# A change to a kernel

A Trainium2 kernel in Tile for eight cores. Each change is traced through the code before it is run; then its result is given, and at the end why.

## The inputs

From the reference program:

~~~python
kernel_name = 'mk_adj_preln_d2_adj_r2_103d2d'
_drawn_inputs = setup_float32
def setup_float32(seed: int=0):
    np.random.seed(seed)
    _w = jnp.asarray
    def _rec_inputs():
        import jax
        import jax.numpy as jnp
        _gk = jax.random.key(0)
        x = -0.000929 + 1 * jax.random.normal(jax.random.fold_in(_gk, 1), (4096, 128), jnp.float32)
        _w = (1.0 + jnp.arange(4096, dtype=jnp.float32)) ** (-0.5)
        _w = _w / _w.mean()
        _pij = jnp.clip(0.000976562 * _w[:, None] * _w[None, :], 0.0, 1.0)
        _a = jax.random.uniform(jax.random.fold_in(_gk, 2), (4096, 4096)) < _pij
        _a = jnp.logical_or(_a, jnp.eye(4096, dtype=bool))
        _af = _a.astype(jnp.float32)
        adj = _af
        return (x, adj)
    x, adj = _rec_inputs()
    def _L0_gnn_setup():
        import jax, jax.numpy as jnp
        import numpy as np
        N = 4096
        D = 128
        EDGE_P = 0.005
        key = jax.random.key(0)
        kx, ka, kb = jax.random.split(key, 3)
        x = jax.random.normal(kx, (N, D), dtype=jnp.float32)
        adj = (jax.random.uniform(ka, (N, N)) < EDGE_P).astype(jnp.float32)
        adj = jnp.maximum(adj, jnp.eye(N, dtype=jnp.float32))
        beta = jax.random.uniform(kb, (1,), dtype=jnp.float32)
        return {'x': x, 'adj': adj, 'beta': beta}
    _L0_gnn_all = _L0_gnn_setup()
    _L0_gnn_in = {k: v for k, v in _L0_gnn_all.items() if k in ('beta',)}
    del _L0_gnn_all
    def _L1_gnn_setup():
        import jax, jax.numpy as jnp
        import numpy as np
        key = jax.random.key(0)
        k1, k2, k3, k4 = jax.random.split(key, 4)
        n, in_dim, out_dim = (8192, 128, 128)
        h = jax.random.normal(k1, (n, in_dim), dtype=jnp.float32)
        adj = jax.random.uniform(k2, (n, n), dtype=jnp.float32)
        W_self = jax.random.normal(k3, (in_dim, out_dim), dtype=jnp.float32) * (1.0 / np.sqrt(in_dim))
        W_neigh = jax.random.normal(k4, (in_dim, out_dim), dtype=jnp.float32) * (1.0 / np.sqrt(in_dim))
        return {'h': h, 'adj': adj, 'W_self': W_self, 'W_neigh': W_neigh}
    _L1_gnn_all = _L1_gnn_setup()
    _L1_gnn_in = {k: v for k, v in _L1_gnn_all.items() if k in ('W_self', 'W_neigh')}
    del _L1_gnn_all
    return {'x': x, 'adj': adj, 'L0_gnn_beta': _L0_gnn_in['beta'], 'L1_gnn_W_self': _L1_gnn_in['W_self'], 'L1_gnn_W_neigh': _L1_gnn_in['W_neigh']}
def setup_float32(seed=0):
    import zlib
    import numpy as np
    out = dict(_drawn_inputs(seed))
    spreads = {}
    factors = {}
    for name, (base, spread) in spreads.items():
        noise = np.random.default_rng([zlib.crc32(name.encode()), seed]).standard_normal(out[name].shape)
        drawn = base * np.exp(spread * noise) if base else spread * noise
        out[name] = jnp.asarray(drawn.astype(out[name].dtype))
    for name, factor in factors.items():
        out[name] = (out[name] * factor).astype(out[name].dtype)
    return out
def setup_inputs():
    return {k: jnp.asarray(v).astype(jnp.bfloat16) for k, v in setup_float32(0).items()}
~~~

## The kernel

This version passes the check below.

~~~python
from concourse import mybir
import concourse.bass as bass
from concourse.masks import make_identity
A = mybir.ActivationFunctionType
O = mybir.AluOpType
BF = mybir.dt.bfloat16
F32 = mybir.dt.float32
def input_shard_spec():
    return {}
def kernel(tc, ins, outs):
    nc = tc.nc
    x, adj, beta = ins["x"], ins["adj"], ins["L0_gnn_beta"]
    wself, wneigh = ins["L1_gnn_W_self"], ins["L1_gnn_W_neigh"]
    out = outs[0]
    groups = [list(range(8))]
    pid = nc.sync.partition_id()
    xv = x.rearrange("(kq r b j two) d -> kq r j b (two d)", kq=4, r=8, b=2, j=32, two=2)
    av = adj.rearrange("(kp r b j two) (kq c) -> b two kq r j kp c", kp=4, r=8, b=2, j=32, two=2, kq=4)
    ov = out.rearrange("(kq r b j two) d -> b kq j r (two d)", kq=4, r=8, b=2, j=32, two=2)
    with tc.sbuf_pool(name="const", bufs=1) as cp, \
            tc.sbuf_pool(name="work", bufs=2) as wp, \
            tc.sbuf_pool(name="ee", bufs=3) as ep, \
            tc.psum_pool(name="psS", bufs=2) as psS, \
            tc.psum_pool(name="psA", bufs=2) as psA, \
            tc.psum_pool(name="psT", bufs=2) as psT:
        xo = cp.tile([128, 4, 128], BF, name="xo")
        for kq in range(4):
            nc.sync.dma_start(
                out=xo[kq * 32:(kq + 1) * 32].rearrange("p (b t) d -> p b (t d)", b=2),
                in_=xv[kq, bass.ds(pid, 1)].rearrange("r j b e -> (r j) b e"))
        ident = cp.tile([128, 128], BF, name="ident")
        make_identity(nc, ident[:])
        ws = cp.tile([128, 128], BF, name="ws")
        wn = cp.tile([128, 128], BF, name="wn")
        bt = cp.tile([128, 1], BF, name="bt")
        nc.scalar.dma_start(out=bt[:], in_=beta[:].partition_broadcast(128))
        nc.scalar.dma_start(out=ws[:], in_=wself[:, :])
        nc.scalar.dma_start(out=wn[:], in_=wneigh[:, :])
        btf = cp.tile([128, 1], F32, name="btf")
        nc.vector.tensor_copy(btf[:], bt[:])
        araw = [cp.tile([128, 4, 1024], BF, name=f"araw{s}") for s in range(4)]
        aT = [cp.tile([128, 16, 128, 2], BF, name=f"aT{s}") for s in range(4)]
        for s in range(4):
            for kq in range(4):
                nc.sync.dma_start(
                    out=araw[s][kq * 32:(kq + 1) * 32],
                    in_=av[s // 2, s % 2, kq, bass.ds(pid, 1)].rearrange("r j kp c -> (r j) kp c"))
        mine_h = cp.tile([128, 4, 130], BF, name="mine_h")
        mine_t = cp.tile([128, 512], BF, name="mine_t")
        hq = cp.tile([128, 512], BF, name="hq")
        every_h = cp.tile([128, 8, 4, 130], BF, name="every_h")
        every_t = cp.tile([128, 8, 512], BF, name="every_t")
        mine_g = [cp.tile([128, 130], BF, name=f"mine_g{s}") for s in range(4)]
        every_g = [cp.tile([128, 8, 130], BF, name=f"every_g{s}") for s in range(4)]
        mine_f = [cp.tile([128, 2, 128], BF, name=f"mine_f{b}") for b in range(2)]
        every_f = [cp.tile([128, 8, 256], BF, name=f"every_f{b}") for b in range(2)]
        nc.gpsimd.memset(mine_h[:, :, 128:130], 1.0)
        for s in range(4):
            nc.gpsimd.memset(mine_g[s][:, 128:130], 1.0)
        neghalf = cp.tile([128, 8], F32, name="neghalf")
        nc.gpsimd.memset(neghalf[:], -0.5)
        with tc.collective(replica_groups=groups, sems=8,
                           shared_outs=[every_h[:], every_t[:]] + [g[:] for g in every_g]
                           + [f[:] for f in every_f]) as cc:
            st = cp.tile([128, 4, 6], F32, name="st")
            mv = cp.tile([128, 4, 2], F32, name="mv")
            z0 = cp.tile([128, 4, 128], BF, name="z0")
            sq = cp.tile([128, 4, 128], BF, name="sq")
            vs = cp.tile([128, 8], F32, name="vs")
            s2 = cp.tile([128, 4], F32, name="s2")
            pw = cp.tile([128, 8], F32, name="pw")
            for s in range(4):
                nc.vector.bn_stats(st[:, s, :], xo[:, s, :])
                nc.vector.bn_aggr(mv[:, s, :], st[:, s, :])
                nc.vector.tensor_scalar(z0[:, s, :], xo[:, s, :], mv[:, s, 0:1], 0.0, op0=O.subtract, op1=O.max)
                nc.scalar.activation(sq[:, s, :], z0[:, s, :], A.Square, accum_out=s2[:, s:s + 1])
            nc.vector.tensor_scalar(vs[:, 0:4], mv[:, :, 1], 1e-5, None, op0=O.add)
            nc.vector.scalar_tensor_tensor(vs[:, 4:8], vs[:, 0:4], 1e-7, s2[:], op0=O.mult, op1=O.add)
            nc.gpsimd.tensor_tensor(pw[:], vs[:], neghalf[:], op=O.pow)
            hn = cp.tile([128, 4, 128], BF, name="hn")
            tp = psT.tile([128, 512], BF, name="tp", tag="misc")
            for s in range(4):
                nc.vector.tensor_scalar(hn[:, s, :], z0[:, s, :], pw[:, 4 + s:5 + s], None, op0=O.mult)
                nc.tensor.transpose(tp[:, s * 128:(s + 1) * 128], hn[:, s, :], ident[:])
            nc.vector.tensor_copy(mine_t[:], tp[:])
            nc.scalar.activation(hq[:], tp[:], A.Copy, scale=btf[:, 0:1])
            cc.remote_dma_broadcast_einops(every_t[:], mine_t[:], remote_sem=cc.sems[0], repeat="R p f -> S p R f")
            cc.wait_inc(cc.sems[0], 16, acquire=[every_t[:]])
            for s in range(4):
                nc.vector.tensor_scalar(mine_h[:, s, 0:128], z0[:, s, :], pw[:, s:s + 1], None, op0=O.mult)
            cc.remote_dma_broadcast_einops(every_h[:], mine_h[:], remote_sem=cc.sems[1], repeat="R p s f -> S p R s f")
            cc.wait_inc(cc.sems[1], 16, acquire=[every_h[:]])
            base = [cp.tile([128, 128], F32, name=f"base{s}") for s in range(4)]
            for s in range(4):
                nc.vector.transpose(
                    aT[s][:].rearrange("p m q t -> p m (q t)").bitcast(F32).rearrange("p m (kp j) -> p kp m j", j=32),
                    araw[s][:].bitcast(F32).rearrange("p kp (m c) -> p kp m c", c=32))
                acc = psA.tile([128, 129], F32, name="acc", tag="acc")
                for c in range(4):
                    sp = psS.tile([128, 4, 2, 128], F32, name="sp", tag="sp")
                    for mm in range(4):
                        m = c * 4 + mm
                        for par in range(2):
                            kt = m * 2 + par
                            r, sl = kt // 4, kt % 4
                            nc.tensor.matmul(sp[:, mm, par, :], every_t[:, r, sl * 128:(sl + 1) * 128],
                                             hq[:, s * 128:(s + 1) * 128], start=True, stop=True)
                    e = ep.tile([128, 4, 128, 2], BF, name="e", tag="e")
                    nc.scalar.activation(e[:].rearrange("p m q t -> p m t q"), sp[:], A.Exp)
                    pt = ep.tile([128, 4, 128, 2], BF, name="pt", tag="pt")
                    nc.vector.tensor_tensor(pt[:], e[:], aT[s][:, c * 4:(c + 1) * 4], op=O.mult)
                    for mm in range(4):
                        m = c * 4 + mm
                        for par in range(2):
                            kt = m * 2 + par
                            r, sl = kt // 4, kt % 4
                            nc.tensor.matmul(acc[:], pt[:, mm, :, par], every_h[:, r, sl, 0:129],
                                             start=(kt == 0), stop=(kt == 31))
                ri = wp.tile([128, 1], F32, name="ri", tag="ri")
                nc.vector.reciprocal(ri[:], acc[:, 128:129])
                x1 = wp.tile([128, 128], F32, name="x1", tag="x1")
                nc.vector.scalar_tensor_tensor(x1[:], acc[:, 0:128], ri[:, 0:1], xo[:, s, :], op0=O.mult, op1=O.add)
                st1 = wp.tile([128, 6], F32, name="st1", tag="st1")
                mv1 = wp.tile([128, 2], F32, name="mv1", tag="mv1")
                nc.vector.bn_stats(st1[:], x1[:])
                nc.vector.bn_aggr(mv1[:], st1[:])
                z1 = wp.tile([128, 128], BF, name="z1", tag="z1")
                nc.vector.tensor_scalar(z1[:], x1[:], mv1[:, 0:1], 0.0, op0=O.subtract, op1=O.max)
                v1 = wp.tile([128, 1], F32, name="v1", tag="v1")
                rs = wp.tile([128, 1], F32, name="rs", tag="rs")
                nc.vector.tensor_scalar(v1[:], mv1[:, 1:2], 1e-5, None, op0=O.add)
                nc.gpsimd.tensor_tensor(rs[:], v1[:], neghalf[:, 0:1], op=O.pow)
                tp1 = psT.tile([128, 128], BF, name="tp1", tag="misc")
                nc.tensor.transpose(tp1[:], z1[:], ident[:])
                z1t = wp.tile([128, 128], BF, name="z1t", tag="z1t")
                nc.vector.tensor_copy(z1t[:], tp1[:])
                gp = psT.tile([128, 256], F32, name="gp", tag="misc")
                nc.tensor.matmul(gp[:, 0:128], z1t[:], wn[:], start=True, stop=True)
                nc.tensor.matmul(gp[:, 128:256], z1t[:], ws[:], start=True, stop=True)
                nc.vector.tensor_scalar(mine_g[s][:, 0:128], gp[:, 0:128], rs[:, 0:1], None, op0=O.mult)
                cc.remote_dma_broadcast_einops(every_g[s][:], mine_g[s][:], remote_sem=cc.sems[2 + s],
                                               repeat="R p f -> S p R f")
                cc.wait_inc(cc.sems[2 + s], 16, acquire=[every_g[s][:]])
                nc.vector.scalar_tensor_tensor(base[s][:], gp[:, 128:256], rs[:, 0:1], x1[:], op0=O.mult, op1=O.add)
            a2 = [psS.tile([128, 2, 512], F32, name="a2", tag="sp") for _ in range(2)]
            for sl in range(4):
                for s in range(4):
                    for r in range(8):
                        kt = r * 4 + sl
                        nc.tensor.matmul(a2[s // 2][:, s % 2, 0:129], aT[s][:, kt // 2, :, kt % 2],
                                         every_g[sl][:, r, 0:129], start=(sl == 0 and r == 0),
                                         stop=(sl == 3 and r == 7))
            for s in range(4):
                rd = wp.tile([128, 1], F32, name="rd", tag="rd")
                ap = a2[s // 2][:, s % 2, :]
                nc.vector.tensor_scalar(rd[:], ap[:, 128:129], 1.0, None, op0=O.max)
                nc.vector.reciprocal(rd[:], rd[:])
                nc.vector.scalar_tensor_tensor(mine_f[s // 2][:, s % 2, :], ap[:, 0:128], rd[:, 0:1], base[s][:],
                                               op0=O.mult, op1=O.add)
            for b in range(2):
                cc.remote_dma_broadcast_einops(every_f[b][:], mine_f[b][:].rearrange("p t d -> p (t d)"),
                                               remote_sem=cc.sems[6 + b], repeat="R p f -> S p R f")
                cc.wait_inc(cc.sems[6 + b], 16, acquire=[every_f[b][:]])
            for b in range(2):
                for kq in range(4):
                    nc.sync.dma_start(out=ov[b, kq], in_=every_f[b][kq * 32:(kq + 1) * 32])
~~~

## The check

Each version is built for the chip and then run in the instruction-level simulator with its race detector on. The run must end, and the outputs must be finite and agree with the reference within bounds. A version can fail by a data race, a semaphore race, a deadlock, NaN or inf, wrong values, a read of memory that it has not written, or a refusal by the build. The simulator fills memory that was never written with NaN and refuses most reads of bytes that still belong to an earlier tile. Tile gives a tile its slot at its first write; tiles of one tag take their slots in the order in which the code first writes them, while other ready work may be reordered; a deadlock over slots is found when the kernel is built.

## Change 1, to the kernel above

~~~diff
--- before.py
+++ after.py
@@ -3,8 +3,10 @@
 from concourse.masks import make_identity
 A = mybir.ActivationFunctionType
 O = mybir.AluOpType
+E = mybir.EngineType
 BF = mybir.dt.bfloat16
 F32 = mybir.dt.float32
+POOL_CHUNKS = (1, 4, 6, 9, 11)
 def input_shard_spec():
     return {}
 def kernel(tc, ins, outs):
@@ -14,111 +16,145 @@
     out = outs[0]
     groups = [list(range(8))]
     pid = nc.sync.partition_id()
-    xv = x.rearrange("(kq r b j two) d -> kq r j b (two d)", kq=4, r=8, b=2, j=32, two=2)
-    av = adj.rearrange("(kp r b j two) (kq c) -> b two kq r j kp c", kp=4, r=8, b=2, j=32, two=2, kq=4)
-    ov = out.rearrange("(kq r b j two) d -> b kq j r (two d)", kq=4, r=8, b=2, j=32, two=2)
+    xv = x.rearrange("(p r s) d -> r p s d", r=8, s=4)
+    av = adj.rearrange("(kp j r s) (kq c) -> s r kq j kp c", kp=4, j=32, r=8, s=4, kq=4)
+    ov = out.rearrange("(p r b t) d -> b p r (t d)", r=8, b=2, t=2)
     with tc.sbuf_pool(name="const", bufs=1) as cp, \
             tc.sbuf_pool(name="work", bufs=2) as wp, \
-            tc.sbuf_pool(name="ee", bufs=3) as ep, \
+            tc.sbuf_pool(name="ee", bufs=6) as ep, \
             tc.psum_pool(name="psS", bufs=2) as psS, \
-            tc.psum_pool(name="psA", bufs=2) as psA, \
-            tc.psum_pool(name="psT", bufs=2) as psT:
-        xo = cp.tile([128, 4, 128], BF, name="xo")
-        for kq in range(4):
-            nc.sync.dma_start(
-                out=xo[kq * 32:(kq + 1) * 32].rearrange("p (b t) d -> p b (t d)", b=2),
-                in_=xv[kq, bass.ds(pid, 1)].rearrange("r j b e -> (r j) b e"))
-        ident = cp.tile([128, 128], BF, name="ident")
-        make_identity(nc, ident[:])
-        ws = cp.tile([128, 128], BF, name="ws")
-        wn = cp.tile([128, 128], BF, name="wn")
-        bt = cp.tile([128, 1], BF, name="bt")
-        nc.scalar.dma_start(out=bt[:], in_=beta[:].partition_broadcast(128))
-        nc.scalar.dma_start(out=ws[:], in_=wself[:, :])
-        nc.scalar.dma_start(out=wn[:], in_=wneigh[:, :])
-        btf = cp.tile([128, 1], F32, name="btf")
-        nc.vector.tensor_copy(btf[:], bt[:])
-        araw = [cp.tile([128, 4, 1024], BF, name=f"araw{s}") for s in range(4)]
-        aT = [cp.tile([128, 16, 128, 2], BF, name=f"aT{s}") for s in range(4)]
-        for s in range(4):
-            for kq in range(4):
-                nc.sync.dma_start(
+            tc.psum_pool(name="psA", bufs=1) as psA, \
+            tc.psum_pool(name="psT", bufs=1) as psT, \
+            tc.psum_pool(name="psL", bufs=1) as psL:
+        def ct(shape, dt, name):
+            return cp.tile(shape, dt, name=name)
+        xo = ct([128, 4, 128], BF, "xo")
+        ident = ct([128, 128], BF, "ident")
+        ws, wn = ct([128, 128], BF, "ws"), ct([128, 128], BF, "wn")
+        bt, btf = ct([128, 1], BF, "bt"), ct([128, 1], F32, "btf")
+        araw = [ct([128, 4, 1024], BF, f"araw{s}") for s in range(4)]
+        aT = [ct([128, 2, 8, 128, 2], BF, f"aT{s}") for s in range(4)]
+        mine_h = ct([128, 4, 130], BF, "mine_h")
+        mine_t = [ct([128, 2, 128], BF, f"mine_t{b}") for b in range(2)]
+        hq = ct([128, 4, 128], BF, "hq")
+        every_h = ct([128, 8, 4, 130], BF, "every_h")
+        every_t = [ct([128, 8, 2, 128], BF, f"every_t{b}") for b in range(2)]
+        mine_g = [ct([128, 130], BF, f"mine_g{s}") for s in range(4)]
+        every_g = [ct([128, 8, 130], BF, f"every_g{s}") for s in range(4)]
+        mine_f = [ct([128, 2, 128], BF, f"mine_f{b}") for b in range(2)]
+        every_f = [ct([128, 8, 256], BF, f"every_f{b}") for b in range(2)]
+        st = ct([128, 4, 6], F32, "st")
+        mv = ct([128, 4, 2], F32, "mv")
+        z0 = ct([128, 4, 128], BF, "z0")
+        sq = ct([128, 4, 128], BF, "sq")
+        s2 = ct([128, 4], F32, "s2")
+        rn = ct([128, 4], F32, "rn")
+        rh = ct([128, 4], F32, "rh")
+        hn = ct([128, 4, 128], BF, "hn")
+        junk = ct([128, 512], BF, "junk")
+        je = ct([128, 1], F32, "je")
+        with tc.collective(replica_groups=groups, sems=9,
+                           shared_outs=[every_h[:]] + [t[:] for t in every_t] + [g[:] for g in every_g]
+                           + [f[:] for f in every_f]) as cc, \
+                tc.manual_schedule(engines={E.PE, E.Activation, E.DVE, E.Pool, E.SP}):
+            def bcast(dst, src, k, pat):
+                cc.remote_dma_broadcast_einops(dst[:], src[:], remote_sem=cc.sems[k], repeat=pat)
+                cc.wait_inc(cc.sems[k], 16, acquire=[dst[:]])
+            def load_adj(s):
+                return [nc.sync.dma_start(
                     out=araw[s][kq * 32:(kq + 1) * 32],
-                    in_=av[s // 2, s % 2, kq, bass.ds(pid, 1)].rearrange("r j kp c -> (r j) kp c"))
-        mine_h = cp.tile([128, 4, 130], BF, name="mine_h")
-        mine_t = cp.tile([128, 512], BF, name="mine_t")
-        hq = cp.tile([128, 512], BF, name="hq")
-        every_h = cp.tile([128, 8, 4, 130], BF, name="every_h")
-        every_t = cp.tile([128, 8, 512], BF, name="every_t")
-        mine_g = [cp.tile([128, 130], BF, name=f"mine_g{s}") for s in range(4)]
-        every_g = [cp.tile([128, 8, 130], BF, name=f"every_g{s}") for s in range(4)]
-        mine_f = [cp.tile([128, 2, 128], BF, name=f"mine_f{b}") for b in range(2)]
-        every_f = [cp.tile([128, 8, 256], BF, name=f"every_f{b}") for b in range(2)]
-        nc.gpsimd.memset(mine_h[:, :, 128:130], 1.0)
-        for s in range(4):
-            nc.gpsimd.memset(mine_g[s][:, 128:130], 1.0)
-        neghalf = cp.tile([128, 8], F32, name="neghalf")
-        nc.gpsimd.memset(neghalf[:], -0.5)
-        with tc.collective(replica_groups=groups, sems=8,
-                           shared_outs=[every_h[:], every_t[:]] + [g[:] for g in every_g]
-                           + [f[:] for f in every_f]) as cc:
-            st = cp.tile([128, 4, 6], F32, name="st")
-            mv = cp.tile([128, 4, 2], F32, name="mv")
-            z0 = cp.tile([128, 4, 128], BF, name="z0")
-            sq = cp.tile([128, 4, 128], BF, name="sq")
-            vs = cp.tile([128, 8], F32, name="vs")
-            s2 = cp.tile([128, 4], F32, name="s2")
-            pw = cp.tile([128, 8], F32, name="pw")
-            for s in range(4):
+                    in_=av[s, bass.ds(pid, 1), kq].rearrange("r j kp c -> (r j) kp c")) for kq in range(4)]
+            nc.scalar.dma_start(out=bt[:], in_=beta[:].partition_broadcast(128))
+            nc.sync.dma_start(out=xo[:], in_=xv[bass.ds(pid, 1)].rearrange("r p s d -> (r p) s d"))
+            load_adj(0)
+            make_identity(nc, ident[:])
+            nc.vector.memset(junk[:], 0.0)
+            nc.vector.memset(je[:], 0.0)
+            nc.scalar.activation(je[:], je[:], A.Exp)
+            nc.gpsimd.memset(mine_h[:, :, 128:130], 1.0)
+            for s in range(4):
+                nc.gpsimd.memset(mine_g[s][:, 128:130], 1.0)
+            nc.vector.tensor_copy(btf[:], bt[:])
+            warm = psS.tile([128, 2, 512], F32, name="warm", tag="sp")
+            for i in range(8):
+                nc.tensor.matmul(warm[:, i % 2, :], junk[:, 0:128], junk[:], start=True, stop=True)
+            def stats(s):
                 nc.vector.bn_stats(st[:, s, :], xo[:, s, :])
                 nc.vector.bn_aggr(mv[:, s, :], st[:, s, :])
                 nc.vector.tensor_scalar(z0[:, s, :], xo[:, s, :], mv[:, s, 0:1], 0.0, op0=O.subtract, op1=O.max)
                 nc.scalar.activation(sq[:, s, :], z0[:, s, :], A.Square, accum_out=s2[:, s:s + 1])
-            nc.vector.tensor_scalar(vs[:, 0:4], mv[:, :, 1], 1e-5, None, op0=O.add)
-            nc.vector.scalar_tensor_tensor(vs[:, 4:8], vs[:, 0:4], 1e-7, s2[:], op0=O.mult, op1=O.add)
-            nc.gpsimd.tensor_tensor(pw[:], vs[:], neghalf[:], op=O.pow)
-            hn = cp.tile([128, 4, 128], BF, name="hn")
-            tp = psT.tile([128, 512], BF, name="tp", tag="misc")
-            for s in range(4):
-                nc.vector.tensor_scalar(hn[:, s, :], z0[:, s, :], pw[:, 4 + s:5 + s], None, op0=O.mult)
-                nc.tensor.transpose(tp[:, s * 128:(s + 1) * 128], hn[:, s, :], ident[:])
-            nc.vector.tensor_copy(mine_t[:], tp[:])
-            nc.scalar.activation(hq[:], tp[:], A.Copy, scale=btf[:, 0:1])
-            cc.remote_dma_broadcast_einops(every_t[:], mine_t[:], remote_sem=cc.sems[0], repeat="R p f -> S p R f")
-            cc.wait_inc(cc.sems[0], 16, acquire=[every_t[:]])
-            for s in range(4):
-                nc.vector.tensor_scalar(mine_h[:, s, 0:128], z0[:, s, :], pw[:, s:s + 1], None, op0=O.mult)
-            cc.remote_dma_broadcast_einops(every_h[:], mine_h[:], remote_sem=cc.sems[1], repeat="R p s f -> S p R s f")
-            cc.wait_inc(cc.sems[1], 16, acquire=[every_h[:]])
-            base = [cp.tile([128, 128], F32, name=f"base{s}") for s in range(4)]
-            for s in range(4):
+            def normed(b):
+                sl = slice(2 * b, 2 * b + 2)
+                nc.vector.scalar_tensor_tensor(rn[:, sl], mv[:, sl, 1], 1e-7, s2[:, sl], op0=O.mult, op1=O.add)
+                nc.vector.tensor_scalar(rn[:, sl], rn[:, sl], 1e-12, -0.5, op0=O.add, op1=O.pow)
+                tp = psT.tile([128, 2, 128], BF, name="tp", tag="misc")
+                for t in range(2):
+                    s = 2 * b + t
+                    nc.vector.tensor_scalar(hn[:, s, :], z0[:, s, :], rn[:, s:s + 1], None, op0=O.mult)
+                    nc.tensor.transpose(tp[:, t], hn[:, s, :], ident[:])
+                nc.vector.tensor_copy(mine_t[b][:], tp[:])
+                last = nc.scalar.activation(hq[:, sl], tp[:], A.Copy, scale=btf[:, 0:1])
+                bcast(every_t[b], mine_t[b], b, "R p t f -> S p R t f")
+                return last
+            stats(0)
+            stats(1)
+            stats(2)
+            normed(0)
+            stats(3)
+            normed(1)
+            nc.vector.tensor_scalar(rh[:], mv[:, :, 1], 1e-5, -0.5, op0=O.add, op1=O.pow)
+            for s in range(4):
+                h_last = nc.vector.tensor_scalar(mine_h[:, s, 0:128], z0[:, s, :], rh[:, s:s + 1], None, op0=O.mult)
+            bcast(every_h, mine_h, 2, "R p s f -> S p R s f")
+            first = True
+            for s in range(1, 4):
+                for ins_ in load_adj(s):
+                    if first:
+                        tc.add_manual_dep(ins_.ins, h_last.ins.name, mybir.DependencyInfo(mybir.DependencyClass.Sync, mybir.DependencyReason.DATA), reason="order of loads")
+                        first = False
+                if s == 1:
+                    nc.sync.dma_start(out=wn[:], in_=wneigh[:, :])
+                    nc.sync.dma_start(out=ws[:], in_=wself[:, :])
+            def T(s, kp):
                 nc.vector.transpose(
-                    aT[s][:].rearrange("p m q t -> p m (q t)").bitcast(F32).rearrange("p m (kp j) -> p kp m j", j=32),
-                    araw[s][:].bitcast(F32).rearrange("p kp (m c) -> p kp m c", c=32))
-                acc = psA.tile([128, 129], F32, name="acc", tag="acc")
-                for c in range(4):
-                    sp = psS.tile([128, 4, 2, 128], F32, name="sp", tag="sp")
-                    for mm in range(4):
-                        m = c * 4 + mm
-                        for par in range(2):
-                            kt = m * 2 + par
-                            r, sl = kt // 4, kt % 4
-                            nc.tensor.matmul(sp[:, mm, par, :], every_t[:, r, sl * 128:(sl + 1) * 128],
-                                             hq[:, s * 128:(s + 1) * 128], start=True, stop=True)
-                    e = ep.tile([128, 4, 128, 2], BF, name="e", tag="e")
-                    nc.scalar.activation(e[:].rearrange("p m q t -> p m t q"), sp[:], A.Exp)
-                    pt = ep.tile([128, 4, 128, 2], BF, name="pt", tag="pt")
-                    nc.vector.tensor_tensor(pt[:], e[:], aT[s][:, c * 4:(c + 1) * 4], op=O.mult)
-                    for mm in range(4):
-                        m = c * 4 + mm
-                        for par in range(2):
-                            kt = m * 2 + par
-                            r, sl = kt // 4, kt % 4
-                            nc.tensor.matmul(acc[:], pt[:, mm, :, par], every_h[:, r, sl, 0:129],
-                                             start=(kt == 0), stop=(kt == 31))
+                    aT[s][:].rearrange("p b r q t -> p (b r) (q t)").bitcast(F32)[:, :, kp * 32:(kp + 1) * 32],
+                    araw[s][:, kp, :].bitcast(F32).rearrange("p (j r b) -> p b r j", r=8, b=2))
+            sps, es, pts, accs = {}, {}, {}, {}
+            def S(i):
+                s, c = divmod(i, 4)
+                b, r0 = c // 2, (c % 2) * 4
+                sps[i] = sp = psS.tile([128, 4, 2, 128], F32, name="sp", tag="sp")
+                for rr in range(4):
+                    for par in range(2):
+                        nc.tensor.matmul(sp[:, rr, par, :], every_t[b][:, r0 + rr, par, :], hq[:, s, :],
+                                         start=True, stop=True)
+            def X(i):
+                es[i] = e = ep.tile([128, 4, 128, 2], BF, name="e", tag="e")
+                nc.scalar.activation(e[:].rearrange("p m q t -> p m t q"), sps[i][:], A.Exp)
+            def M(i):
+                s, c = divmod(i, 4)
+                b, r0 = c // 2, (c % 2) * 4
+                pts[i] = pt = ep.tile([128, 4, 128, 2], BF, name="pt", tag="pt")
+                eng = nc.gpsimd if i in POOL_CHUNKS else nc.vector
+                eng.tensor_tensor(pt[:], es[i][:], aT[s][:, b, r0:r0 + 4], op=O.mult)
+            done = {}
+            def PV(i):
+                s, c = divmod(i, 4)
+                b, r0 = c // 2, (c % 2) * 4
+                if s not in accs:
+                    accs[s] = psA.tile([128, 129], F32, name="acc", tag="acc")
+                    done[s] = 0
+                for rr in range(4):
+                    for par in range(2):
+                        nc.tensor.matmul(accs[s][:], pts[i][:, rr, :, par], every_h[:, r0 + rr, 2 * b + par, 0:129],
+                                         start=(done[s] == 0), stop=(done[s] == 31))
+                        done[s] += 1
+            x1s, rss, z1ts = {}, {}, {}
+            def LN1(s):
+                acc = accs[s]
                 ri = wp.tile([128, 1], F32, name="ri", tag="ri")
                 nc.vector.reciprocal(ri[:], acc[:, 128:129])
-                x1 = wp.tile([128, 128], F32, name="x1", tag="x1")
+                x1s[s] = x1 = ct([128, 128], F32, f"x1_{s}")
                 nc.vector.scalar_tensor_tensor(x1[:], acc[:, 0:128], ri[:, 0:1], xo[:, s, :], op0=O.mult, op1=O.add)
                 st1 = wp.tile([128, 6], F32, name="st1", tag="st1")
                 mv1 = wp.tile([128, 2], F32, name="mv1", tag="mv1")
@@ -126,41 +162,62 @@
                 nc.vector.bn_aggr(mv1[:], st1[:])
                 z1 = wp.tile([128, 128], BF, name="z1", tag="z1")
                 nc.vector.tensor_scalar(z1[:], x1[:], mv1[:, 0:1], 0.0, op0=O.subtract, op1=O.max)
-                v1 = wp.tile([128, 1], F32, name="v1", tag="v1")
-                rs = wp.tile([128, 1], F32, name="rs", tag="rs")
-                nc.vector.tensor_scalar(v1[:], mv1[:, 1:2], 1e-5, None, op0=O.add)
-                nc.gpsimd.tensor_tensor(rs[:], v1[:], neghalf[:, 0:1], op=O.pow)
+                rss[s] = rs = ct([128, 1], F32, f"rs{s}")
+                nc.vector.tensor_scalar(rs[:], mv1[:, 1:2], 1e-5, -0.5, op0=O.add, op1=O.pow)
                 tp1 = psT.tile([128, 128], BF, name="tp1", tag="misc")
                 nc.tensor.transpose(tp1[:], z1[:], ident[:])
-                z1t = wp.tile([128, 128], BF, name="z1t", tag="z1t")
+                z1ts[s] = z1t = ct([128, 128], BF, f"z1t{s}")
                 nc.vector.tensor_copy(z1t[:], tp1[:])
-                gp = psT.tile([128, 256], F32, name="gp", tag="misc")
-                nc.tensor.matmul(gp[:, 0:128], z1t[:], wn[:], start=True, stop=True)
-                nc.tensor.matmul(gp[:, 128:256], z1t[:], ws[:], start=True, stop=True)
-                nc.vector.tensor_scalar(mine_g[s][:, 0:128], gp[:, 0:128], rs[:, 0:1], None, op0=O.mult)
-                cc.remote_dma_broadcast_einops(every_g[s][:], mine_g[s][:], remote_sem=cc.sems[2 + s],
-                                               repeat="R p f -> S p R f")
-                cc.wait_inc(cc.sems[2 + s], 16, acquire=[every_g[s][:]])
-                nc.vector.scalar_tensor_tensor(base[s][:], gp[:, 128:256], rs[:, 0:1], x1[:], op0=O.mult, op1=O.add)
-            a2 = [psS.tile([128, 2, 512], F32, name="a2", tag="sp") for _ in range(2)]
-            for sl in range(4):
+                gp = psT.tile([128, 128], F32, name="gp", tag="misc")
+                nc.tensor.matmul(gp[:], z1t[:], wn[:], start=True, stop=True)
+                nc.vector.tensor_scalar(mine_g[s][:, 0:128], gp[:], rs[:, 0:1], None, op0=O.mult)
+                bcast(every_g[s], mine_g[s], 3 + s, "R p f -> S p R f")
+            for kp in range(4):
+                T(0, kp)
+            pend = []
+            S(0)
+            for i in range(16):
+                X(i)
+                if i < 15:
+                    S(i + 1)
+                for j in list(pend):
+                    if i >= j + (4 if j in POOL_CHUNKS else 2):
+                        PV(j)
+                        pend.remove(j)
+                        if done[j // 4] == 32:
+                            LN1(j // 4)
+                M(i)
+                if i < 12:
+                    T(i // 4 + 1, i % 4)
+                pend.append(i)
+            for j in pend:
+                PV(j)
+            LN1(3)
+            base = [ct([128, 128], F32, f"base{s}") for s in range(4)]
+            a2 = [psL.tile([128, 129], F32, name=f"a2_{s}") for s in range(2)]
+            a2.append(psS.tile([128, 129], F32, name="a2_2", tag="sp"))
+            a2.append(psS.tile([128, 129], F32, name="a2_3", tag="sp"))
+            def L1(s, sl):
+                for r in range(8):
+                    nc.tensor.matmul(a2[s][:], aT[s][:, sl // 2, r, :, sl % 2], every_g[sl][:, r, 0:129],
+                                     start=(sl == 0 and r == 0), stop=(sl == 3 and r == 7))
+            for s in range(4):
+                gs = psT.tile([128, 128], F32, name="gs", tag="misc")
+                nc.tensor.matmul(gs[:], z1ts[s][:], ws[:], start=True, stop=True)
+                nc.vector.scalar_tensor_tensor(base[s][:], gs[:], rss[s][:, 0:1], x1s[s][:], op0=O.mult, op1=O.add)
+            for sl in range(3):
                 for s in range(4):
-                    for r in range(8):
-                        kt = r * 4 + sl
-                        nc.tensor.matmul(a2[s // 2][:, s % 2, 0:129], aT[s][:, kt // 2, :, kt % 2],
-                                         every_g[sl][:, r, 0:129], start=(sl == 0 and r == 0),
-                                         stop=(sl == 3 and r == 7))
-            for s in range(4):
+                    L1(s, sl)
+            for s in range(4):
+                L1(s, 3)
                 rd = wp.tile([128, 1], F32, name="rd", tag="rd")
-                ap = a2[s // 2][:, s % 2, :]
-                nc.vector.tensor_scalar(rd[:], ap[:, 128:129], 1.0, None, op0=O.max)
-                nc.vector.reciprocal(rd[:], rd[:])
-                nc.vector.scalar_tensor_tensor(mine_f[s // 2][:, s % 2, :], ap[:, 0:128], rd[:, 0:1], base[s][:],
+                nc.vector.tensor_scalar(rd[:], a2[s][:, 128:129], 1.0, -1.0, op0=O.max, op1=O.pow)
+                nc.vector.scalar_tensor_tensor(mine_f[s // 2][:, s % 2, :], a2[s][:, 0:128], rd[:, 0:1], base[s][:],
                                                op0=O.mult, op1=O.add)
+                if s % 2:
+                    b = s // 2
+                    cc.remote_dma_broadcast_einops(every_f[b][:], mine_f[b][:].rearrange("p t d -> p (t d)"),
+                                                   remote_sem=cc.sems[7 + b], repeat="R p f -> S p R f")
+                    cc.wait_inc(cc.sems[7 + b], 16, acquire=[every_f[b][:]])
             for b in range(2):
-                cc.remote_dma_broadcast_einops(every_f[b][:], mine_f[b][:].rearrange("p t d -> p (t d)"),
-                                               remote_sem=cc.sems[6 + b], repeat="R p f -> S p R f")
-                cc.wait_inc(cc.sems[6 + b], 16, acquire=[every_f[b][:]])
-            for b in range(2):
-                for kq in range(4):
-                    nc.sync.dma_start(out=ov[b, kq], in_=every_f[b][kq * 32:(kq + 1) * 32])
+                nc.sync.dma_start(out=ov[b], in_=every_f[b][:])
~~~

### Trace

1. The hunks in order.
   - Header: adds `E` and `POOL_CHUNKS = (1, 4, 6, 9, 11)`.
   - Views and pools: new `xv`, `av`, `ov`. `ee` goes to 6 buffers, `psA` and `psT` go from 2 to 1, and `psL` is new.
   - Setup: tiles come through `ct`. `every_t` is split in two, and there are 9 semaphores. `tc.manual_schedule` names PE, Activation, DVE, Pool and SP.
   - Prologue: a `warm` tile under tag `sp`, `stats`, `normed`, and `pow` moved to VectorE.
   - Loads of `araw1..3` come later, with one manual dependency. `T` transposes one `kp` at a time.
   - Attention: functions `S`, `X`, `M`, `PV`, `LN1`, driven by a 16-trip loop with a `pend` list. Some `M` calls run on GpSimd.
   - Tail: `a2` is split over `psL` and `sp`. `base` comes from a separate `gs` matmul. Two output DMAs.

2. Index layout. The global row is `p*32 + r*4 + s`. `xv` takes rank `r` and gives partition p and slot s. `av` rows `(kp j r s)` have p = kp*32+j, the same numbering. A column is `kq*1024 + c`, and `T` reads c as `(j r b)` over F32 pairs, so the pair is t and s = 2b+t. A block transpose sends input partition kq*32+j(row), column j(key), to partition kq*32+j(key), at q = kp*32+j(row). `aT[s][:, b, r, q, t]` therefore holds the key (p, r, 2b+t). `M` uses `aT[s][:, b, r0:r0+4]` and `S` uses `every_t[b][:, r0+rr, par, :]`, which agree. `PV` uses `every_h[:, r0+rr, 2*b+par]`, which agrees too. `L1` uses `aT[s][:, sl//2, r, :, sl%2]` with `every_g[sl][:, r]`, also consistent.

3. Operand legality. `T` has an output of shape [128, 16, 32] and an input of shape [128, 2, 8, 32]. Both have 512 elements in the same order. The Trainium skill does not say whether ranks must match, so this stays a small risk. GpSimd `M` reads `es[i]` and `aT`, both SBUF, so the no-PSUM rule holds. The one-PSUM-input rule for VectorE holds in `LN1`: in the `x1` line `acc` is the only tensor from PSUM, and the pointer scalar `ri` is in SBUF.

4. PSUM space. `sp`: [128, 4, 2, 128] F32 is 4 KiB, two banks, times 2 buffers is 4. `acc` 1, `misc` 1. `psL` has two named tiles of one bank each, 2. The sum is 8 banks of 8. That fits exactly.

5. Tag `sp`. The order of first writes is `warm`, sp0, sp1, and so on. Does `S(i+1)` wait on something later? sp1 needs `warm` free, and `warm` has only its eight matmuls. sp2 needs `X(0)`; in trip 1 `S(2)` is written after `X(0)`. The last trip writes no `S`. `a2_2` and `a2_3` need sp14 and sp15 read by `X(14)` and `X(15)`, which are earlier lines. No cycle in this tag.

6. Tag `misc` with one buffer. `normed(0)`: two transposes, then the copy to `mine_t[0]` and the activation to `hq`. Only then does `normed(1)` write its `tp`. In `LN1`, `tp1` is copied out before `gp` is first written, and `gp` is read by `mine_g`. Each `gs` is read by its `base` line before the next. All readers precede the next first write, so this closes.

7. Tags `e` and `pt` with 6 buffers. The longest delay is 4 trips: `pt` of chunk j is read by trip j+4, while 6 buffers run short no earlier than `M(j+6)`. Trip j+6 comes later than j+4, so this closes.

8. Tag `acc`, now `bufs=1`. `accs[s]` is made at the first `PV` of row block s, and the slot is free only after `LN1(s)` reads it. `LN1(s)` is emitted when `done[s] == 32`, that is, after all four chunks of s. Question: does the list ever run a chunk of s+1 before the last chunk of s? The rule is `i >= j + (4 if j in POOL_CHUNKS else 2)`. By hand:
   - i=2: PV(0). i=4: PV(2). i=5: `pend` is [1, 3, 4]; PV(1) since 5>=5, PV(3) since 5>=5; `done[0]` = 32, LN1(0).
   - i=7: PV(5), first write of acc 1, after LN1(0). Fine. i=8: PV(4). i=9: PV(7); `done[1]` = 24.
   - i=10: `pend` is [6, 8, 9]; PV(6) since 10>=10, `done[1]` = 32, LN1(1); then PV(8), first write of acc 2. Fine, because the list is walked in ascending order.
   - i=12: PV(10). i=13: PV(9) since 13>=13; `done[2]` = 24. Chunk 11 remains and needs i>=15.
   - i=14: `pend` is [11, 12, 13]. Chunk 11: 14>=15 is false. Chunk 12: not in `POOL_CHUNKS`, 14>=14 is true, so PV(12) runs. `divmod(12, 4)` gives s=3, so `accs[3]` is created and first written here.
   - i=15: chunk 11 runs, `done[2]` = 32, LN1(2); then PV(13).

9. Following trip 14. The first matmul of PV(12) needs the only `acc` slot. That slot belongs to `accs[2]`, whose remaining accessors are the eight matmuls of PV(11) and the reads in LN1(2): `nc.vector.reciprocal(ri[:], acc[:, 128:129])` and the `x1` line. These are traced in trip 15. PV(11) is on TensorE, after PV(12) in program order.

10. Could the order be mended by the scheduler? The new line `tc.manual_schedule(engines={E.PE, ...})` covers PE; its definition is not printed, and its name and its engine set indicate that the written order is kept there. Then PV(12) stands at the head of TensorE waiting for a release that needs PV(11) behind it. LN1(2) on VectorE waits on PV(11) too. That is a closed cycle: acc 3 waits on the release of acc 2, the release waits on LN1(2), LN1(2) waits on PV(11), and PV(11) sits behind PV(12). It depends on no timing. If the scheduler were free to hoist PV(11) the cycle would open, since PV(11) needs only pt 11, `every_h` and acc 2; the manual order removes that.

11. Is another slot possible? `psA` is `bufs=1`, and both tiles carry `tag="acc"`. The original had 2 buffers, with which acc 3 would have taken the slot of acc 1. No second slot exists here.

12. The rest, briefly. Semaphores: `every_t` uses 0 and 1, `every_h` 2, `every_g` 3 to 6, `every_f` 7 and 8. Nine are declared, each for one broadcast with its own wait of 16, so none is shared. `rn` adds 1e-12 after `1e-7*var + s2`, and the dropped `1e-5*1e-7` is the same 1e-12, so the values agree. `max(x,1)` to the power -1 is the reciprocal. `junk` and `je` are set by memset before they are read. The late `araw1` load waits on `h_last`, an earlier VectorE line that needs only `xo` and `load_adj(0)`-independent data, so it makes no second cycle.

13. Weighing. The layout, banks, other tags and semaphores hold. The `acc` cycle at trip 14 is certain in written order and is met when slots are assigned at the build. The rank mismatch in `T` is the only thing that could come earlier, as a builder refusal, and nothing shows it is refused. The forecast is a deadlock over the single `acc` slot, with PV(12) issued before PV(11).

Verdict before the run: it deadlocks (chance of passing: 5 in 100).

### Result

The version deadlocked.

~~~text
concourse.bass_interp.DeadlockException: Deadlock detected!
Tile acc_603 (needed by I-604, InstMatmult from kernel.py::149) is waiting for a slot of tag 'acc' (without tag= or offset=, a tile's tag is its name) of pool 'psA' (bufs=1); all of that tag's slots are held by acc_524.
If the tiles on a line above must be live at the same time, raise bufs= for their tag or give some of them another tag.
Core 0, ins I-605, InstMatmult from kernel.py::149 deadlocked waiting for instruction I-604, InstMatmult from kernel.py::149 to start in instruction I-605
Core 0, ins I-606, InstMatmult from kernel.py::149 deadlocked waiting for instruction I-605, InstMatmult from kernel.py::149 to start in instruction I-606
Core 0, ins I-618, InstMatmult from kernel.py::149 deadlocked waiting for instruction I-617, InstMatmult from kernels/tile_own_b
~~~

## Trying a fix

Steps 8 to 10 found this. `acc_603`, needed by I-604, is `accs[3]` at PV(12); `acc_524`, holding the single `psA` slot, is `accs[2]`, awaiting PV(11). Eight banks are full, so the repair adds no buffer: it holds back a row block while an older one is pending.

~~~diff
--- before.py
+++ after.py
@@ -182,5 +182,5 @@
                     S(i + 1)
                 for j in list(pend):
-                    if i >= j + (4 if j in POOL_CHUNKS else 2):
+                    if j // 4 == pend[0] // 4 and i >= j + (4 if j in POOL_CHUNKS else 2):
                         PV(j)
                         pend.remove(j)
~~~

At trip 14 chunk 12 is held because `pend[0]` is 11. Trip 15 runs PV(11), LN1(2), PV(12) and PV(13), and the closing loop runs PV(14) and PV(15). Other trips are unchanged, every block still counts 32 matmuls, and no PSUM is added. `pt` 12 is read later, but no more than five `pt` tiles, 11 to 15, are then unread, so six buffers still suffice. The remaining risk is a fault in the tail that the deadlock hid. Chance of passing: 87 in 100.

The patched version stopped with an error in the simulator.

~~~text
concourse.bass_interp.WorkerFailure: Worker process crashed during simulation: 1 (exit code 1), 2 (exit code 1), 3 (exit code 1), 5 (exit code 1), 6 (exit code 1), 7 (exit code 1), 8 (exit code 1)
Worker 1 raised NotImplementedError: DVE TensorScalarPtr wait:S[DVE_88]>=13 out=[dt.float32@rn_155_set:[[4, 128], [1, 2]]] in=[dt.float32@rn_155_set:[[4, 128], [1, 2]], 0.000000000001, -0.5] op0=AluOpType.add reverse0=False op1=AluOpType.pow reverse1=False apply_transpose=False is_tensor_scalar_addr=False is_scalar_tensor_tensor=False is_tensor_tensor_scan=False negate_second_output=False  update:S[DVE_88]++1 layer=timed_kernel: pow has no VectorE implementation on trn2 (neuron-cc rejects it); use GpSimd
(The other workers' errors are in this exception's `raised`, and on stderr.)
~~~

### A second try, on top of the first

The first fault is gone: no `acc` deadlock is reported, and the simulator now executes instructions, where a fault it hid shows. Worker 1 stops at a `TensorScalarPtr` on `rn`, with two columns per partition and the constants 0.000000000001 and -0.5. That is the second `rn` line in `normed`: change 1 fused `pow` into a VectorE `tensor_scalar`, and the message says that `pow` has no VectorE implementation on trn2. The workers 2, 3, 5, 6, 7 and 8 also crashed; their texts are not shown. The same slip stands at `rh`, at `rs` in `LN1` and at `rd` in the tail. A repair can move the three -0.5 powers to GpSimd, where the passing kernel ran them as `tensor_tensor` with `neghalf`, and give `rd` its `reciprocal` back. All operands are in SBUF, except that the `rd` line reads PSUM and cannot move to GpSimd.

~~~diff
--- before.py
+++ after.py
@@ -51,4 +51,5 @@
         rn = ct([128, 4], F32, "rn")
         rh = ct([128, 4], F32, "rh")
+        neghalf = ct([128, 4], F32, "neghalf")
         hn = ct([128, 4, 128], BF, "hn")
         junk = ct([128, 512], BF, "junk")
@@ -72,4 +73,5 @@
             nc.vector.memset(je[:], 0.0)
             nc.scalar.activation(je[:], je[:], A.Exp)
+            nc.gpsimd.memset(neghalf[:], -0.5)
             nc.gpsimd.memset(mine_h[:, :, 128:130], 1.0)
             for s in range(4):
@@ -87,5 +89,6 @@
                 sl = slice(2 * b, 2 * b + 2)
                 nc.vector.scalar_tensor_tensor(rn[:, sl], mv[:, sl, 1], 1e-7, s2[:, sl], op0=O.mult, op1=O.add)
-                nc.vector.tensor_scalar(rn[:, sl], rn[:, sl], 1e-12, -0.5, op0=O.add, op1=O.pow)
+                nc.vector.tensor_scalar(rn[:, sl], rn[:, sl], 1e-12, None, op0=O.add)
+                nc.gpsimd.tensor_tensor(rn[:, sl], rn[:, sl], neghalf[:, 0:2], op=O.pow)
                 tp = psT.tile([128, 2, 128], BF, name="tp", tag="misc")
                 for t in range(2):
@@ -103,5 +106,6 @@
             stats(3)
             normed(1)
-            nc.vector.tensor_scalar(rh[:], mv[:, :, 1], 1e-5, -0.5, op0=O.add, op1=O.pow)
+            nc.vector.tensor_scalar(rh[:], mv[:, :, 1], 1e-5, None, op0=O.add)
+            nc.gpsimd.tensor_tensor(rh[:], rh[:], neghalf[:], op=O.pow)
             for s in range(4):
                 h_last = nc.vector.tensor_scalar(mine_h[:, s, 0:128], z0[:, s, :], rh[:, s:s + 1], None, op0=O.mult)
@@ -164,5 +168,6 @@
                 nc.vector.tensor_scalar(z1[:], x1[:], mv1[:, 0:1], 0.0, op0=O.subtract, op1=O.max)
                 rss[s] = rs = ct([128, 1], F32, f"rs{s}")
-                nc.vector.tensor_scalar(rs[:], mv1[:, 1:2], 1e-5, -0.5, op0=O.add, op1=O.pow)
+                nc.vector.tensor_scalar(rs[:], mv1[:, 1:2], 1e-5, None, op0=O.add)
+                nc.gpsimd.tensor_tensor(rs[:], rs[:], neghalf[:, 0:1], op=O.pow)
                 tp1 = psT.tile([128, 128], BF, name="tp1", tag="misc")
                 nc.tensor.transpose(tp1[:], z1[:], ident[:])
@@ -212,5 +217,6 @@
                 L1(s, 3)
                 rd = wp.tile([128, 1], F32, name="rd", tag="rd")
-                nc.vector.tensor_scalar(rd[:], a2[s][:, 128:129], 1.0, -1.0, op0=O.max, op1=O.pow)
+                nc.vector.tensor_scalar(rd[:], a2[s][:, 128:129], 1.0, None, op0=O.max)
+                nc.vector.reciprocal(rd[:], rd[:])
                 nc.vector.scalar_tensor_tensor(mine_f[s // 2][:, s % 2, :], a2[s][:, 0:128], rd[:, 0:1], base[s][:],
                                                op0=O.mult, op1=O.add)
~~~

No `pow` is left on VectorE, and the GpSimd form is the one that the passing kernel used. The new GpSimd lines wait only on earlier lines, as do their VectorE readers, so the written order of Pool and DVE closes no cycle. `neghalf` holds 16 bytes per partition and is written first. In-place powers are elementwise, each element read before its write. What remains is a fault further on, in the chunk products on GpSimd or the tail, that this stop still hides. Chance of passing: 84 in 100.

The patched version passed the check.

The run confirms both patches together. The first was also run without the second: the deadlock was gone and the run stopped at `pow`. The second was not run without the first, and the patched version was not run on a chip. They cure both faults. The order test holds back only `PV(12)`, from trip 14 to trip 15, and so gives up its place ahead of `PV(11)`. The powers leave VectorE, so that part of change 1 is given up; the single `acc` buffer and the GpSimd chunk products stay. No other place needs mending.

## Why change 1 failed

A tile of a one-buffer tag gets the slot only when every access to the earlier tile is done, so where the engine of the new tile's first write keeps the written order, neither an access to the earlier tile on that engine, nor anything there that another engine's access waits for, may be written after that first write. The rule comes from the code and the first message. Before the change `psA` had two buffers, and each row block was finished and read before the next began.

The second rule comes from the simulator's message: VectorE has no `pow` on trn2. The original ran `pow` on GpSimd and used `reciprocal` for `rd`.

On a chip. The build stops while the instructions are being ordered, so no program exists and nothing reaches a chip.

The trace in hindsight. Steps 8 and 10 decided the first result and hold: `done[2]` is 24 after trip 13, and chunk 11 needs trip 15. Step 11 is right too: with two buffers, block 3 would have taken block 1's slot. Step 10 rested on `tc.manual_schedule`, whose definition is not printed; the deadlock is consistent with its reading that PE keeps the written order. Step 3's doubt over the ranks in `T` is settled: the patched version passed with `T` unchanged. Step 12 compared the values that the `pow` lines give, but did not ask whether VectorE can run `pow`; that was the second fault, which the deadlock hid.

To carry over. When a software pipeline gives chunks different delays and cuts an accumulator tag to one buffer, run the pending list by hand across each block boundary and check that, on the engine that writes the accumulator, no chunk of the next block is written before the last chunk of the current one, or before anything else there that the readers of the current one wait for. When an operation moves to another engine, check that the engine has it, as well as that the values agree.
